# A change to a kernel

A Trainium2 kernel in Tile for eight cores. Each change is traced through the code before it is run; then its result is given, and at the end why.

## The inputs

From the reference program:

~~~python
kernel_name = 'mk_sandwich_d1_jaxref_r4_b49a8e'
~~~

The reference program's inputs, by name, type and shape, before any split over the cores:

~~~text
L0_attn_input_tensor: bfloat16 [8, 1024, 256]
L0_attn_Wx: bfloat16 [512, 256]
L0_attn_Wz: bfloat16 [512, 256]
L0_attn_conv_w: bfloat16 [512, 1, 4]
L0_attn_conv_b: bfloat16 [512]
L0_attn_Wb: bfloat16 [512, 512]
L0_attn_Wc: bfloat16 [512, 512]
L0_attn_Wdt: bfloat16 [8, 512]
L0_attn_b_dt: bfloat16 [8]
L0_attn_log_a: bfloat16 [8]
L0_attn_d_param: bfloat16 [8]
L0_attn_gn_w: bfloat16 [512]
L0_attn_gn_b: bfloat16 [512]
L0_attn_Wout: bfloat16 [256, 512]
L0_ffn_w1: bfloat16 [1024, 256]
L0_ffn_b1: bfloat16 [1024]
L0_ffn_w2: bfloat16 [256, 1024]
L0_ffn_b2: bfloat16 [256]
~~~

## The kernel

This version passes the check below.

~~~python
import ml_dtypes
import numpy as np
import concourse.bass as bass
from concourse import mybir
from concourse.libnrt import PhysicalAddress, logical_to_physical_core_id
from concourse.replica_groups import get_dma_mask_from_physical
AF = mybir.ActivationFunctionType
OP = mybir.AluOpType
BF = mybir.dt.bfloat16
F32 = mybir.dt.float32
EPS = 1e-5
P = 128
def input_shard_spec():
    return {"L0_attn_input_tensor": (("core_a", "core_b", "hbm"), None, None)}
def _bc(ap, n):
    return ap.unsqueeze(len(ap.shape)).to_broadcast([*ap.shape, n])
def kernel(tc, ins, outs):
    nc = tc.nc
    out = outs[0]
    pe, dve, act, pool = nc.tensor, nc.vector, nc.scalar, nc.gpsimd
    x_in = ins["L0_attn_input_tensor"]
    Wx, Wz, Wb, Wc = (ins["L0_attn_" + n] for n in ("Wx", "Wz", "Wb", "Wc"))
    Wdt, Wout = ins["L0_attn_Wdt"], ins["L0_attn_Wout"]
    w1, w2 = ins["L0_ffn_w1"], ins["L0_ffn_w2"]
    xt = x_in[0].rearrange("(t p) d -> p t d", p=P)
    ii = np.arange(P)
    bf = ml_dtypes.bfloat16
    cf32 = np.zeros((P, 4, P), np.float32)
    cf32[:, 0] = ii[:, None] <= ii[None, :]
    cf32[:, 1] = ii[:, None] > ii[None, :]
    cf32[:, 2] = np.eye(P)
    cf32[:, 3] = (ii[:, None] // 64 == ii[None, :] // 64) / 64.0
    d_cf32 = nc.inline_tensor(cf32, name="c_f32")
    d_ident = nc.inline_tensor(np.eye(P).astype(bf), name="c_ident")
    cen = (np.eye(256) - 1.0 / 256).reshape(2, P, 256).transpose(1, 0, 2)
    d_cen = nc.inline_tensor(np.ascontiguousarray(cen).astype(bf), name="c_cen")
    rr = np.zeros((47, 4, 8, P), np.float32)
    for hp in range(4):
        rr[hp:12:4, hp] = 1.0
    for i in range(32):
        rr[15 + i, :, :, i::32] = 1.0
    d_rhs = nc.inline_tensor(rr.reshape(47, 4096).astype(bf), name="c_rhs")
    ll = np.ones((35, 8, 4, P), np.float32)
    for i in range(32):
        for b in range(4):
            ll[3 + i, :, b] = np.where(ii > 32 * b + i, -30000.0, 0.0)
    d_lhs = nc.inline_tensor(ll.reshape(35, 4096).astype(bf), name="c_lhs")
    with (
        tc.sbuf_pool(name="const", bufs=1) as cp,
        tc.sbuf_pool(name="work", bufs=2) as wp,
        tc.psum_pool(name="psA", bufs=4) as psA,
        tc.psum_pool(name="psY", bufs=2) as psY,
        tc.psum_pool(name="psS", bufs=2) as psS,
        tc.tile_pool(name="dram", bufs=1, space=bass.MemoryType.DRAM) as dp,
    ):
        def st(shape, dt, name):
            return cp.tile(shape, dt, name=name)
        def after(a, b):
            tc.add_manual_dep(a.ins, b.ins.name, mybir.DependencyInfo(mybir.DependencyClass.NoSync, mybir.DependencyReason.DATA), reason="order")
            return a
        ET = mybir.EngineType
        ssd_cm = tc.sbuf_pool(name="ssd", bufs=1)
        sp = ssd_cm.__enter__()
        x = st([P, 8, 256], BF, "x")
        ident = st([P, P], BF, "ident")
        cen = st([P, 2, 256], BF, "cen")
        cf = st([P, 4, P], F32, "cf")
        cw = st([P, 4, 4], BF, "cw")
        cb = st([P, 4], BF, "cb")
        wdt_n = st([8, 512], BF, "wdt_n")
        won = st([P, 2, 512], BF, "won")
        dpar = st([P, 4], BF, "dpar")
        loga = st([P, 8], BF, "loga")
        bdt = st([P, 8], BF, "bdt")
        gnw = st([P, 4], BF, "gnw")
        gnb = st([P, 4], BF, "gnb")
        b1 = st([P, 8], BF, "b1")
        b2 = st([1, 256], BF, "b2")
        w2n = st([P, 2, 1024], BF, "w2n")
        for q in range(4):
            (nc.scalar if q % 2 else nc.sync).dma_start(out=x[:, 2 * q:2 * q + 2, :], in_=xt[:, 2 * q:2 * q + 2, :])
        nc.gpsimd.dma_start(out=ident[:], in_=d_ident[:, :])
        lnt = nc.scalar.preload_act_table_set("natural_log_exp_and_others")
        nc.gpsimd.dma_start(out=cw[:], in_=ins["L0_attn_conv_w"][:, :, :].rearrange("(c p) o k -> p c (o k)", p=P))
        nc.gpsimd.dma_start(out=cb[:], in_=ins["L0_attn_conv_b"][:].rearrange("(c p) -> p c", p=P))
        for hh in range(2):
            nc.gpsimd.dma_start(out=dpar[hh * 64:(hh + 1) * 64, :], in_=ins["L0_attn_d_param"][:].rearrange("(a b) -> b a", b=2)[hh:hh + 1, :].to_broadcast([64, 4]))
        nc.gpsimd.dma_start(out=wdt_n[:], in_=Wdt[:, :])
        def load_T(w, rows, cols, name, eng):
            t = st([P, cols // P, rows], BF, name)
            for k in range(cols // P):
                eng.dma_start_transpose(out=t[:, k, :], in_=w[:, k * P:(k + 1) * P])
            return t
        wxT = load_T(Wx, 512, 256, "wxT", nc.sync)
        wzT = load_T(Wz, 512, 256, "wzT", nc.sync)
        rhsD = sp.tile([P, 4, 8, P], BF, name="rhsD")
        lhsD = sp.tile([P, 8, 4, P], BF, name="lhsD")
        nc.sync.dma_start(out=cf[:], in_=d_cf32[:, :, :])
        nc.sync.dma_start(out=bdt[:], in_=ins["L0_attn_b_dt"][:].unsqueeze(0).to_broadcast([P, 8]))
        nc.sync.dma_start(out=loga[:], in_=ins["L0_attn_log_a"][:].unsqueeze(0).to_broadcast([P, 8]))
        wbT = load_T(Wb, 512, 512, "wbT", nc.sync)
        wcT = load_T(Wc, 512, 512, "wcT", nc.sync)
        for hh in range(2):
            nc.sync.dma_start(out=rhsD[hh * 64:hh * 64 + 47, :, :, :].rearrange("p h c i -> p (h c i)"), in_=d_rhs[:, :])
            nc.sync.dma_start(out=lhsD[hh * 64 + 12:hh * 64 + 47, :, :, :].rearrange("p c b j -> p (c b j)"), in_=d_lhs[:, :])
        nc.sync.dma_start(out=cen[:], in_=d_cen[:, :, :])
        nc.sync.dma_start(out=won[:], in_=Wout[:, :].rearrange("(t p) k -> p t k", p=P))
        w1T = load_T(w1, 1024, 256, "w1T", nc.sync)
        nc.sync.dma_start(out=w2n[:], in_=w2[:, :].rearrange("(t p) k -> p t k", p=P))
        nc.sync.dma_start(out=gnw[:], in_=ins["L0_attn_gn_w"][:].rearrange("(c p) -> p c", p=P))
        nc.sync.dma_start(out=gnb[:], in_=ins["L0_attn_gn_b"][:].rearrange("(c p) -> p c", p=P))
        nc.sync.dma_start(out=b1[:], in_=ins["L0_ffn_b1"][:].rearrange("(c p) -> p c", p=P))
        nc.sync.dma_start(out=b2[:], in_=ins["L0_ffn_b2"][:].unsqueeze(0))
        tri, ups, idf, blk = (cf[:, i, :] for i in range(4))
        zt = st([P, 512], BF, "zt")
        dve.memset(zt[:], 0.0)
        xp = st([P, 4, 1028], BF, "xp")
        dve.memset(xp[:, :, 0:4], 0.0)
        mhalf = st([P, 8], F32, "mhalf")
        pool.memset(mhalf[:], -0.5)
        ones_bf = st([P, P], BF, "ones_bf")
        onesf = st([P, P], F32, "onesf")
        def warm(n, behind=None):
            psw = psS.tile([P, 512], F32, name="pss")
            for i in range(n):
                w = pe.matmul(psw[:], lhsT=zt[:, 0:P], rhs=zt[:], start=True, stop=True)
                if behind is not None:
                    after(w, behind)
        warm(10)
        def rstd(o, v, s=1.0):
            if s == 1.0:
                pool.tensor_scalar(out=o, in0=v, scalar1=EPS, scalar2=None, op0=OP.add)
            else:
                pool.tensor_scalar(out=o, in0=v, scalar1=s, scalar2=EPS, op0=OP.mult, op1=OP.add)
            pool.tensor_tensor(out=o, in0=o, in1=mhalf[:, 0:o.shape[-1]], op=OP.pow)
        def ln_stats(src, mv):
            bst = wp.tile([P, 6], F32, name="bst", bufs=4)
            dve.bn_stats(out=bst[:], in_=src)
            dve.bn_aggr(out=mv, in_=bst[:])
        xnT = st([P, 2, 1024], BF, "xnT")
        mv1 = st([P, 8, 2], F32, "mv1")
        rs1 = st([P, 8], F32, "rs1")
        xn = st([P, 8, 256], BF, "xn")
        cwf = st([P, 16], F32, "cwf")
        cbf = st([P, 4], F32, "cbf")
        dpf = st([P, 4], F32, "dpf")
        dg = st([P, 8, P], BF, "dg")
        dgd = st([P, 4, P], BF, "dgd")
        epst = st([P, 1], F32, "epst")
        dve.memset(epst[:], EPS)
        def ln1_stats(q):
            q2 = slice(2 * q, 2 * q + 2)
            bst = [wp.tile([P, 6], F32, name="bst", bufs=4) for _ in range(2)]
            for i in range(2):
                dve.bn_stats(out=bst[i][:], in_=x[:, 2 * q + i, :])
            for i in range(2):
                dve.bn_aggr(out=mv1[:, 2 * q + i, :], in_=bst[i][:])
            act.activation(out=rs1[:, q2], in_=mv1[:, q2, 1], func=AF.Ln, bias=epst[:])
            return act.activation(out=rs1[:, q2], in_=rs1[:, q2], func=AF.Exp, scale=-0.5)
        def ln1_apply(q):
            ps = psY.tile([P, 2, 256], BF, name="psy")
            for t in (2 * q, 2 * q + 1):
                dve.tensor_scalar(out=xn[:, t, :], in0=x[:, t, :], scalar1=mv1[:, t, 0:1], scalar2=rs1[:, t:t + 1], op0=OP.subtract, op1=OP.mult)
                for k in range(2):
                    pe.transpose(ps[:, k, (t % 2) * P:(t % 2 + 1) * P], xn[:, t, k * P:(k + 1) * P], ident[:])
            act.copy(out=xnT[:, :, q * 256:(q + 1) * 256], in_=ps[:])
        with tc.manual_schedule(engines={ET.Activation, ET.DVE}):
            ln1_stats(0)
            ln1_stats(1)
            ln1_apply(0)
            ln1_stats(2)
            ln1_apply(1)
            lnl = ln1_stats(3)
            ln1_apply(2)
            ln1_apply(3)
        after(nc.scalar.preload_act_table_set("silu_and_others"), lnl)
        pool.tensor_copy(cwf[:], cw[:].rearrange("p a b -> p (a b)"))
        pool.tensor_copy(cbf[:], cb[:])
        for i in range(8):
            pool.tensor_scalar(out=dg[:, i, :], in0=ident[:], scalar1=cwf[:, i:i + 1], scalar2=None, op0=OP.mult)
        pool.tensor_copy(dpf[:], dpar[:])
        for i in range(4):
            pool.tensor_scalar(out=dgd[:, i, :], in0=ident[:], scalar1=dpf[:, i:i + 1], scalar2=None, op0=OP.mult)
        pool.memset(ones_bf[:], 1.0)
        pool.memset(onesf[:], 1.0)
        sz = st([P, 4, 1024], BF, "sz")
        xc = st([P, 4, 1024], BF, "xc")
        def proj(wT, src, kk, m, n):
            ps = psA.tile([P, 512], F32, name="psa")
            for k in range(kk):
                pe.matmul(ps[:], lhsT=wT[:, k, m * P:(m + 1) * P], rhs=src[:, k, n * 512:(n + 1) * 512], start=k == 0, stop=k == kk - 1)
            return ps
        def conv_pe(m, n):
            ps = psA.tile([P, 512], F32, name="psa")
            for j in range(4):
                pe.matmul(ps[:], lhsT=dg[:, m * 4 + j, :], rhs=xp[:, m, 1 + j + n * 512:1 + j + (n + 1) * 512], start=j == 0, stop=j == 3)
            act.activation(out=xc[:, m, n * 512:(n + 1) * 512], in_=ps[:], func=AF.Silu, bias=cbf[:, m:m + 1])
        def conv_dve(m, n):
            acc = wp.tile([P, 512], F32, name="cacc", bufs=2)
            for j in range(4):
                src = xp[:, m, 1 + j + n * 512:1 + j + (n + 1) * 512]
                w = cwf[:, m * 4 + j:m * 4 + j + 1]
                if j == 0:
                    dve.tensor_scalar(out=acc[:], in0=src, scalar1=w, scalar2=None, op0=OP.mult)
                else:
                    dve.scalar_tensor_tensor(out=acc[:], in0=src, scalar=w, in1=acc[:], op0=OP.mult, op1=OP.add)
            return act.activation(out=xc[:, m, n * 512:(n + 1) * 512], in_=acc[:], func=AF.Silu, bias=cbf[:, m:m + 1])
        for n in range(2):
            for m in (2, 3, 0, 1):
                ps = proj(wxT, xnT, 2, m, n)
                (dve.tensor_copy if m >= 2 else act.copy)(out=xp[:, m, 4 + n * 512:4 + (n + 1) * 512], in_=ps[:])
        for n in range(2):
            for m in range(2):
                conv_pe(m, n)
            for m in (2, 3):
                last = conv_dve(m, n)
        for n in range(2):
            for m in range(4):
                ps = proj(wzT, xnT, 2, m, n)
                zl = act.activation(out=sz[:, m, n * 512:(n + 1) * 512], in_=ps[:], func=AF.Silu)
        wdtT = st([P, 4, 8], BF, "wdtT")
        pst = psS.tile([P, 4, 8], BF, name="pss")
        for k in range(4):
            pe.transpose(pst[:, k, :], wdt_n[:, k * P:(k + 1) * P], ident[0:8, 0:8])
        dve.tensor_copy(wdtT[:], pst[:])
        psd = psS.tile([P, 64], F32, name="pss")
        for c in range(8):
            for k in range(4):
                pe.matmul(psd[:, c * 8:(c + 1) * 8], lhsT=xc[:, k, c * P:(c + 1) * P], rhs=wdtT[:, k, :], start=k == 0, stop=k == 3)
        lnx = after(nc.scalar.preload_act_table_set("natural_log_exp_and_others"), last)
        after(lnx, zl)
        dtr = st([P, 2, 4, 8], F32, "dtr")
        for b in range(2):
            dve.tensor_tensor(out=dtr[:, b].rearrange("p a c -> p c a"), in0=psd[:].rearrange("p (c a b) -> p c a b", b=2, a=4)[:, :, :, b],
                              in1=bdt[:].rearrange("p (a b) -> p a b", b=2)[:, :, b].unsqueeze(1).to_broadcast([P, 8, 4]), op=OP.add)
        dts = st([P, 64], F32, "dts")
        dtf = dtr[:].rearrange("p b a c -> p (b a c)")
        sab = st([P, 64], F32, "sab")
        dve.scalar_tensor_tensor(out=sab[:], in0=dtf, scalar=-1.0, in1=dtf, op0=OP.mult, op1=OP.min)
        after(act.activation(out=sab[:], in_=sab[:], func=AF.Exp), lnx)
        act.activation(out=sab[:], in_=sab[:], func=AF.Ln, bias=1.0)
        dve.scalar_tensor_tensor(out=dts[:], in0=dtf, scalar=0.0, in1=sab[:], op0=OP.max, op1=OP.add)
        ea = st([P, 2, 4], F32, "ea")
        fe = act.activation(out=ea[:], in_=loga[:].rearrange("p (a b) -> p b a", b=2), func=AF.Exp)
        after(fe, lnx)
        dA = st([P, 2, 64], F32, "dA")
        ldt = st([P, 64], F32, "ldt")
        dve.tensor_scalar(out=ldt[:], in0=dts[:], scalar1=1e-30, scalar2=None, op0=OP.max)
        act.activation(out=ldt[:], in_=ldt[:], func=AF.Ln)
        for s in range(2):
            dve.scalar_tensor_tensor(out=dA[:, s].rearrange("p (h c) -> p h c", c=8), in0=dts[:].rearrange("p (h c) -> p h c", c=8), scalar=(-1.0, 1.0)[s],
                                     in1=_bc(ea[:].rearrange("p a b -> p (a b)"), 8), op0=OP.mult, op1=OP.mult)
        bT = st([P, 4, 1024], BF, "bT")
        cT = st([P, 4, 1024], BF, "cT")
        def evac(wT, dst, m):
            for n in range(2):
                ps = proj(wT, xc, 4, m, n)
                (dve.tensor_copy if n else act.copy)(out=dst[:, m, n * 512:(n + 1) * 512], in_=ps[:])
        evac(wbT, bT, 0)
        evac(wbT, bT, 1)
        psc = psS.tile([P, 4, P], F32, name="pss")
        pe.matmul(psc[0:64, 0, :], lhsT=dA[:, 0], rhs=tri, start=True, stop=True)
        pe.matmul(psc[0:64, 1, :], lhsT=dA[:, 1], rhs=tri, start=True, stop=False)
        pe.matmul(psc[0:64, 1, :], lhsT=ldt[:], rhs=idf, start=False, stop=True)
        pe.matmul(psc[:, 2, 0:64], lhsT=ups, rhs=dA[:, 0], start=True, stop=False)
        pe.matmul(psc[:, 2, 0:64], lhsT=idf, rhs=ldt[:], start=False, stop=True)
        pe.matmul(psc[:, 3, 0:64], lhsT=onesf[:], rhs=dA[:, 0], start=True, stop=True)
        ecum = st([64, P], BF, "ecum")
        act.activation(out=ecum[:], in_=psc[0:64, 0, :], func=AF.Exp)
        escr = dp.tile([2, 4096], BF, name="escr")
        E = st([P, 4, 1024], BF, "E")
        spl = st([64, 3, P], BF, "spl")
        spn = st([64, 3, 4, P], BF, "spn")
        rem = st([64, 2, P], F32, "rem")
        def split(o, v, rm):
            n = o.shape[2] if len(o.shape) == 4 else 0
            w = (lambda a: a.unsqueeze(1).to_broadcast([64, n, P])) if n else (lambda a: a)
            f = (lambda r: o[:, r, 0]) if n else (lambda r: o[:, r])
            dve.tensor_copy(o[:, 0], w(v))
            dve.tensor_tensor(out=rm, in0=v, in1=f(0), op=OP.subtract)
            dve.tensor_copy(o[:, 1], w(rm))
            dve.tensor_tensor(out=rm, in0=rm, in1=f(1), op=OP.subtract)
            dve.tensor_copy(o[:, 2], w(rm))
        split(spl[:], psc[0:64, 0, :], rem[:, 0])
        split(spn[:], psc[0:64, 1, :], rem[:, 1])
        nc.sync.dma_start(out=escr[:].rearrange("b (h i) -> (b h) i", i=P), in_=ecum[:])
        for hh in range(2):
            for r in range(3):
                nc.sync.dma_start(out=rhsD[hh * 64 + 12 + r:hh * 64 + 13 + r, :, :, :].rearrange("o h c i -> o (h c i)"), in_=spl[hh * 32:(hh + 1) * 32, r, :])
            if hh == 0:
                for b in range(2):
                    nc.sync.dma_start(out=E[b * 64:(b + 1) * 64, :, :].rearrange("p a t -> p (a t)"), in_=escr[b:b + 1, :].to_broadcast([64, 4096]))
        for hh in range(2):
            for r in range(3):
                nc.gpsimd.dma_start(out=lhsD[hh * 64 + 4 * r:hh * 64 + 4 * r + 4, :, :, :].rearrange("p c b j -> p c (b j)"), in_=spn[hh * 32:(hh + 1) * 32, r, :, :].rearrange("p b j -> p (b j)"))
        wdec = st([P, 2, 4, 8], F32, "wdec")
        act.activation(out=wdec[:].rearrange("p b a c -> p (b a c)"), in_=psc[:, 2, 0:64], func=AF.Exp)
        cdec = st([P, 2, 4, 8], F32, "cdec")
        act.activation(out=cdec[:].rearrange("p b a c -> p (b a c)"), in_=psc[:, 3, 0:64], func=AF.Exp)
        cdh = st([P, 4, 8], F32, "cdh")
        for hh in range(2):
            pool.tensor_copy(cdh[hh * 64:(hh + 1) * 64, :, :], cdec[hh * 64:(hh + 1) * 64, hh, :, :])
        evac(wbT, bT, 2)
        evac(wbT, bT, 3)
        w1s = st([P, 2, 1024], BF, "w1s")
        w2s = st([P, 8, 256], BF, "w2s")
        woc = st([P, 4, 256], BF, "woc")
        al2 = st([P, 2], F32, "al2")
        cm = st([P, 2, 256], BF, "cm")
        def wprep(i):
            if i < 4:
                k, s = i // 2, i % 2
                if s == 0:
                    act.activation(out=w1s[:, k, :], in_=w1T[:, k, :], func=AF.Sign)
                else:
                    act.activation(out=w1T[:, k, :], in_=w1T[:, k, :], func=AF.Abs)
            elif i < 6:
                k = i - 4
                act.activation(out=w2s[:, 4 * k:4 * k + 4, :].rearrange("p a b -> p (a b)"), in_=w2n[:, k, :], func=AF.Abs, accum_out=al2[:, k:k + 1])
            else:
                k = i - 6
                act.activation(out=w2n[:, k, :], in_=w2n[:, k, :], func=AF.Sign)
        def centre_wo():
            for j in range(2):
                ps = psY.tile([P, 2, 256], F32, name="psy")
                for i in range(2):
                    k = 2 * j + i
                    for d in range(2):
                        pe.matmul(ps[:, i, :], lhsT=won[:, d, k * P:(k + 1) * P], rhs=cen[:, d, :], start=d == 0, stop=d == 1)
                act.copy(out=woc[:, 2 * j:2 * j + 2, :], in_=ps[:])
        xtk = sp.tile([P, 8, 512], BF, name="xtk")
        bw = sp.tile([P, 8, 512], BF, name="bw")
        ct = E
        def tok_major(c):
            pst = psY.tile([P, 2, 512], BF, name="psy")
            for k in range(4):
                pe.transpose(pst[:, 0, k * P:(k + 1) * P], xc[:, k, c * P:(c + 1) * P], ident[:])
            for k in range(4):
                pe.transpose(pst[:, 1, k * P:(k + 1) * P], bT[:, k, c * P:(c + 1) * P], ident[:])
            act.copy(out=xtk[:, c, :], in_=pst[:, 0, :])
            for b in range(2):
                dve.tensor_tensor(out=bw[:, c, :].rearrange("p (a b q) -> p a b q", b=2, q=64)[:, :, b], in0=pst[:, 1, :].rearrange("p (a b q) -> p a b q", b=2, q=64)[:, :, b],
                                  in1=_bc(wdec[:, b, :, c], 64), op=OP.mult)
        def ct_part(m):
            dve.tensor_tensor(out=ct[:, m, :], in0=cT[:, m, :], in1=E[:, m, :], op=OP.mult)
        y = st([P, 4, 1024], BF, "y")
        ysz = st([P, 4, 1024], BF, "ysz")
        yst = st([P, 4, 3, 6], F32, "yst")
        def decay(c):
            if c > 7:
                return None
            pd = [psA.tile([P, 4, P], F32, name="psa") for g in range(2)]
            for b in range(4):
                for g in range(2):
                    hs = slice(g * 64, g * 64 + 47)
                    pe.matmul(pd[g][:, :, 32 * b:32 * b + 32], lhsT=lhsD[hs, c, b, :], rhs=rhsD[hs, :, c, 32 * b:32 * b + 32], start=True, stop=True)
            ls = []
            for g in range(2):
                l = wp.tile([P, 4, P], BF, name="L", bufs=4)
                act.activation(out=l[:], in_=pd[g][:], func=AF.Exp)
                ls.append(l)
            return ls
        def scores(c):
            if c > 7:
                return None
            cs = slice(c * P, (c + 1) * P)
            ps = [psA.tile([P, 4, P], F32, name="psa") for g in range(2)]
            for hp in range(4):
                for g in range(2):
                    hs = slice(g * 64, (g + 1) * 64)
                    pe.matmul(ps[g][:, hp, :], lhsT=bT[hs, hp, cs], rhs=cT[hs, hp, cs], start=True, stop=True)
            return ps
        def masked(ps, ls):
            if ps is None:
                return None
            Ms = []
            for g in range(2):
                m = wp.tile([P, 4, P], BF, name="M", bufs=4)
                dve.tensor_tensor(out=m[:], in0=ps[g][:], in1=ls[g][:], op=OP.mult)
                Ms.append(m)
            return Ms
        def state_in(c):
            if c > 6:
                return None
            pss = psS.tile([P, 4, 64], F32, name="pss")
            for hp in range(4):
                for hh in range(2):
                    hq = slice(hp * P + hh * 64, hp * P + (hh + 1) * 64)
                    pe.matmul(pss[hh * 64:(hh + 1) * 64, hp, :], lhsT=bw[:, c, hq], rhs=xtk[:, c, hq], start=True, stop=True)
            return pss
        order = tc.manual_schedule(engines={ET.PE, ET.DVE, ET.Activation})
        order.__enter__()
        for m in range(4):
            evac(wcT, cT, m)
            if m == 3:
                L0 = decay(0)
            tok_major(2 * m)
            if m == 3:
                ps0 = scores(0)
                M = masked(ps0, L0)
                Ln = decay(1)
            elif m:
                ct_part(m - 1)
            if m < 3:
                wprep(m)
            tok_major(2 * m + 1)
        ct_part(2)
        ct_part(3)
        S = None
        for c in range(8):
            cs = slice(c * P, (c + 1) * P)
            Lnn = decay(c + 2)
            pss = state_in(c)
            psn = scores(c + 1)
            if c < 7:
                Sn = wp.tile([P, 4, 64], BF, name="Sn", bufs=3)
                if S is None:
                    dve.tensor_copy(Sn[:], pss[:])
                else:
                    tmp = wp.tile([P, 4, 64], F32, name="stmp")
                    pool.tensor_tensor(out=tmp[:], in0=S[:], in1=_bc(cdh[:, :, c], 64), op=OP.mult)
                    dve.tensor_tensor(out=Sn[:], in0=tmp[:], in1=pss[:], op=OP.add)
            psy = psY.tile([P, 4, P], F32, name="psy")
            for hp in range(4):
                for hh in range(2):
                    hq = slice(hp * P + hh * 64, hp * P + (hh + 1) * 64)
                    pe.matmul(psy[hh * 64:(hh + 1) * 64, hp, :], lhsT=xtk[:, c, hq], rhs=M[hh][:, hp, :], start=hp == 0, stop=False)
            for hp in range(4):
                pe.matmul(psy[:, hp, :], lhsT=dgd[:, hp, :], rhs=xc[:, hp, cs], start=False, stop=S is None and hp == 3)
            if S is not None:
                for hp in range(4):
                    for hh in range(2):
                        hs = slice(hh * 64, (hh + 1) * 64)
                        pe.matmul(psy[hs, hp, :], lhsT=S[hs, hp, :], rhs=ct[hs, hp, cs], start=False, stop=hp == 3)
            M, Ln = masked(psn, Ln), Lnn
            if c < 7:
                S = Sn
            act.copy(out=y[:, :, cs], in_=psy[:])
            pool.tensor_tensor(out=ysz[:, :, cs], in0=y[:, :, cs], in1=sz[:, :, cs], op=OP.mult)
            if c < 5:
                wprep(3 + c)
            if c == 5:
                for k in range(2):
                    dve.tensor_scalar(out=al2[:, k:k + 1], in0=al2[:, k:k + 1], scalar1=1.0 / 1024, scalar2=None, op0=OP.mult)
                for k in range(2):
                    dve.tensor_scalar(out=cm[:, k, :], in0=cen[:, k, :], scalar1=al2[:, k:k + 1], scalar2=None, op0=OP.mult)
            bns = {4: [(0, 0), (1, 0)], 5: [(2, 0), (3, 0)], 6: [(0, 1), (1, 1), (2, 1), (3, 1)], 7: [(0, 2), (1, 2), (2, 2), (3, 2)]}
            for hp, a in bns.get(c, ()):
                lo, hi = ((0, 512), (512, 896), (896, 1024))[a]
                dve.bn_stats(out=yst[:, hp, a, :], in_=psy[:, hp, :] if a == 2 else y[:, hp, lo:hi])
        centre_wo()
        ssd_cm.__exit__(None, None, None)
        ffn_cm = tc.sbuf_pool(name="ffn", bufs=1, reuse_waits="tile")
        fp = ffn_cm.__enter__()
        gmv = st([P, 4, 2], F32, "gmv")
        for hp in range(4):
            dve.bn_aggr(out=gmv[:, hp, :], in_=yst[:, hp, :, :].rearrange("p a b -> p (a b)"))
        gms = st([P, 4], F32, "gms")
        dve.tensor_tensor(out=gms[:], in0=gmv[:, :, 0], in1=gmv[:, :, 0], op=OP.mult)
        dve.tensor_tensor(out=gmv[:, :, 1], in0=gmv[:, :, 1], in1=gms[:], op=OP.add)
        psg = psS.tile([P, 4, 2], F32, name="pss")
        pe.matmul(psg[:].rearrange("p a b -> p (a b)"), lhsT=blk, rhs=gmv[:].rearrange("p a b -> p (a b)"), start=True, stop=True)
        w2p = []
        for j in range(4):
            ps = psA.tile([P, 2, 256], F32, name="psa")
            for i in range(2):
                k = 2 * j + i
                for d in range(2):
                    pe.matmul(ps[:, i, :], lhsT=w2n[:, d, k * P:(k + 1) * P], rhs=cm[:, d, :], start=d == 0, stop=d == 1)
            w2p.append(ps)
        psa1 = psS.tile([P, 8], F32, name="pss")
        for m in range(8):
            for k in range(2):
                pe.matmul(psa1[:, m:m + 1], lhsT=w1T[:, k, m * P:(m + 1) * P], rhs=ones_bf[:, 0:1], start=k == 0, stop=k == 1)
        gm = st([P, 4, 2], F32, "gm")
        dve.tensor_copy(gm[:], psg[:])
        gvar = st([P, 4], F32, "gvar")
        dve.tensor_tensor(out=gms[:], in0=gm[:, :, 0], in1=gm[:, :, 0], op=OP.mult)
        dve.tensor_tensor(out=gvar[:], in0=gm[:, :, 1], in1=gms[:], op=OP.subtract)
        dve.tensor_scalar(out=gvar[:], in0=gvar[:], scalar1=0.0, scalar2=EPS, op0=OP.max, op1=OP.add)
        act.activation(out=gvar[:], in_=gvar[:], func=AF.Ln)
        act.activation(out=gvar[:], in_=gvar[:], func=AF.Exp, scale=-0.5)
        for j in range(2):
            act.copy(out=w2s[:, 2 * j:2 * j + 2, :], in_=w2p[j][:])
        gsc = st([P, 4], F32, "gsc")
        gbi = st([P, 4], F32, "gbi")
        wos = st([P, 2, 4, 256], BF, "wos")
        al1 = st([P, 8], F32, "al1")
        dve.tensor_scalar(out=al1[:], in0=psa1[:], scalar1=1.0 / 256, scalar2=None, op0=OP.mult)
        dve.tensor_tensor(out=gsc[:], in0=gvar[:], in1=gnw[:], op=OP.mult)
        dve.tensor_tensor(out=gms[:], in0=gm[:, :, 0], in1=gsc[:], op=OP.mult)
        dve.tensor_scalar(out=wos[:, 0, 0, :], in0=woc[:, 0, :], scalar1=gsc[:, 0:1], scalar2=None, op0=OP.mult)
        dve.tensor_tensor(out=gbi[:], in0=gnb[:], in1=gms[:], op=OP.subtract)
        for k in range(1, 4):
            dve.tensor_scalar(out=wos[:, 0, k, :], in0=woc[:, k, :], scalar1=gsc[:, k:k + 1], scalar2=None, op0=OP.mult)
        for k in range(2):
            dve.tensor_scalar(out=wos[:, 1, k, :], in0=woc[:, k, :], scalar1=gbi[:, k:k + 1], scalar2=None, op0=OP.mult)
        for k in range(2, 4):
            act.activation(out=wos[:, 1, k, :], in_=woc[:, k, :], func=AF.Copy, scale=gbi[:, k:k + 1])
        for j in range(2, 4):
            act.copy(out=w2s[:, 2 * j:2 * j + 2, :], in_=w2p[j][:])
        order.__exit__(None, None, None)
        b1f = st([P, 8], F32, "b1f")
        pool.tensor_copy(b1f[:], b1[:])
        b2s = st([1, 1], F32, "b2s")
        b2c = st([1, 256], BF, "b2c")
        dve.tensor_reduce(out=b2s[:], in_=b2[:], op=OP.add, axis=mybir.AxisListType.X)
        dve.tensor_scalar(out=b2s[:], in0=b2s[:], scalar1=1.0 / 256, scalar2=None, op0=OP.mult)
        dve.tensor_scalar(out=b2c[:], in0=b2[:], scalar1=b2s[:], scalar2=None, op0=OP.subtract)
        x1 = st([P, 8, 256], BF, "x1")
        x2T = xn[:].rearrange("p (a t) d -> p a (t d)", a=2)
        hT = st([P, 8, 1024], BF, "hT")
        yo = xnT[:].rearrange("p a (t d) -> p (a t) d", d=256)
        land = fp.tile([P, 8, 8, 256], BF, name="land")
        sq2 = st([P, 8], F32, "sq2")
        rs2 = st([P, 8], F32, "rs2")
        mv3 = st([P, 8, 2], F32, "mv3")
        rs3 = st([P, 8], F32, "rs3")
        mv4 = st([P, 8, 2], F32, "mv4")
        rs4 = st([P, 8], F32, "rs4")
        ot = out[0].rearrange("(t p) d -> p t d", p=P)
        lnexp = []
        def rstd_act(o, v, s):
            act.activation(out=o, in_=v, func=AF.Ln, bias=epst[:], scale=s)
            lnexp.append(act.activation(out=o, in_=o, func=AF.Exp, scale=-0.5))
        def rstd2(q, o, v, s):
            if q < 2:
                rstd_act(o, v, s)
            else:
                rstd(o, v, s)
        def attn_out(q):
            ts = (2 * q, 2 * q + 1)
            q2 = slice(2 * q, 2 * q + 2)
            ps = psA.tile([P, 2, 256], F32, name="psa")
            for i, t in enumerate(ts):
                for s, src in ((0, ysz), (1, sz)):
                    for k in range(4):
                        pe.matmul(ps[:, i, :], lhsT=src[:, k, t * P:(t + 1) * P], rhs=wos[:, s, k, :], start=s == 0 and k == 0, stop=s == 1 and k == 3)
            yield
            for i, t in enumerate(ts):
                jk = wp.tile([P, 256], BF, name="jk")
                act.activation(out=jk[:], in_=ps[:, i, :], func=AF.Square, accum_out=sq2[:, t:t + 1])
            rstd2(q, rs2[:, q2], sq2[:, q2], 1.0 / 256)
            yield
            for i, t in enumerate(ts):
                dve.scalar_tensor_tensor(out=x1[:, t, :], in0=ps[:, i, :], scalar=rs2[:, t:t + 1], in1=x[:, t, :], op0=OP.mult, op1=OP.add)
            for i, t in enumerate(ts):
                ln_stats(x1[:, t, :], mv3[:, t, :])
            rstd2(q, rs3[:, q2], mv3[:, q2, 1], 1.0)
            yield
            x2 = wp.tile([P, 2, 256], BF, name="x2", bufs=3)
            pt = psY.tile([P, 2, 256], BF, name="psy")
            for i, t in enumerate(ts):
                dve.tensor_scalar(out=x2[:, i, :], in0=x1[:, t, :], scalar1=mv3[:, t, 0:1], scalar2=rs3[:, t:t + 1], op0=OP.subtract, op1=OP.mult)
                for k in range(2):
                    pe.transpose(pt[:, k, i * P:(i + 1) * P], x2[:, i, k * P:(k + 1) * P], ident[:])
            act.copy(out=x2T[:, :, q * 256:(q + 1) * 256], in_=pt[:])
            yield
        def ffn(n):
            ns = slice(n * 512, (n + 1) * 512)
            pool_, nm = ((psS, "pss"), (psY, "psy"))[n]
            acc = [pool_.tile([P, 2, 256], F32, name=nm) for _ in range(2)]
            for a in acc:
                pe.matmul(a[:], lhsT=ones_bf[0:1, :], rhs=b2c[:].unsqueeze(1).to_broadcast([1, 2, 256]), start=True, stop=False)
            def second(m):
                for j in range(2):
                    for i in range(2):
                        t = 4 * n + 2 * j + i
                        pe.matmul(acc[j][:, i, :], lhsT=hT[:, m, t * P:(t + 1) * P], rhs=w2s[:, m, :], start=False, stop=i == 1 and m == 7)
            for m in range(8):
                ps = proj(w1s, x2T, 2, m, n)
                ge = act.activation(out=hT[:, m, ns], in_=ps[:], func=AF.Gelu, scale=al1[:, m:m + 1], bias=b1f[:, m:m + 1])
                if m >= 2:
                    second(m - 2)
            second(6)
            second(7)
            if n == 1:
                after(nc.scalar.preload_act_table_set("natural_log_exp_and_others"), ge)
            for j in range(2):
                q = 2 * n + j
                q2 = slice(2 * q, 2 * q + 2)
                if q == 3:
                    for i in range(2):
                        t = 2 * q + i
                        jk = wp.tile([P, 256], BF, name="jk")
                        act.activation(out=jk[:], in_=acc[j][:, i, :], func=AF.Square, accum_out=sq2[:, t:t + 1])
                    rstd_act(rs4[:, q2], sq2[:, q2], 1.0 / 256)
                else:
                    for i in range(2):
                        ln_stats(acc[j][:, i, :], mv4[:, 2 * q + i, :])
                    if n == 0:
                        rstd(rs4[:, q2], mv4[:, q2, 1])
                    else:
                        rstd_act(rs4[:, q2], mv4[:, q2, 1], 1.0)
            for j in range(2):
                for i in range(2):
                    t = 4 * n + 2 * j + i
                    dve.scalar_tensor_tensor(out=yo[:, t, :], in0=acc[j][:, i, :], scalar=rs4[:, t:t + 1], in1=x1[:, t, :], op0=OP.mult, op1=OP.add)
        def run(*gens):
            live = []
            pend = list(gens)
            while live or pend:
                if pend:
                    live.append(pend.pop(0))
                for g in list(live):
                    if next(g, "end") == "end":
                        live.remove(g)
        run(attn_out(0), attn_out(1), attn_out(2), attn_out(3))
        after(nc.scalar.preload_act_table_set("gelu_and_others"), lnexp[-1])
        ffn(0)
        ffn(1)
        with tc.collective(replica_groups=[list(range(8))], shared_outs=[land[:]], sems=4) as cc:
            for arm in tc.SwitchCoreId([ET.Pool, ET.SP]):
                lg = int(arm.logical)
                r = lg % 8
                def phys(k):
                    return logical_to_physical_core_id(k, arm.node_id_4)
                if r:
                    tgt = PhysicalAddress.from_phys(phys(lg - r), node_id=arm.node_id_4)
                    mask = get_dma_mask_from_physical(phys(lg), phys(lg - r))
                    for gi in range(4):
                        gs = slice(2 * gi, 2 * gi + 2)
                        cc.remote_dma(land[:, r, gs, :], yo[:, gs, :], remote_sem=cc.sems[gi], pid=tgt.pnc, routing_id=tgt.rid, dma_engine_mask=mask)
                else:
                    cc.wait_entry_barrier(synchronizes=[land[:]])
                    n = sum(bin(get_dma_mask_from_physical(phys(lg + k), phys(lg))).count("1") for k in range(1, 8))
                    for gi in range(4):
                        gs = slice(2 * gi, 2 * gi + 2)
                        nc.sync.dma_start(out=ot[:, gs, :], in_=yo[:, gs, :])
                        cc.wait_inc(cc.sems[gi], n, acquire=[land[:, :, gs, :]])
                        for t in (2 * gi, 2 * gi + 1):
                            nc.sync.dma_start(out=out[1:8, :, :].rearrange("k (t p) d -> p k t d", p=P)[:, :, t, :], in_=land[:, 1:8, t, :])
        ffn_cm.__exit__(None, None, None)
~~~

## The check

Each version is built for the chip and then run in the instruction-level simulator with its race detector on. The run must end, and the outputs must be finite and agree with the reference within bounds. A version can fail by a data race, a semaphore race, a deadlock, NaN or inf, wrong values, a read of memory that it has not written, or a refusal by the build. The simulator fills memory that was never written with NaN and refuses most reads of bytes that still belong to an earlier tile. Tile gives a tile its slot at its first write; tiles of one tag take their slots in the order in which the code first writes them, while other ready work may be reordered; a deadlock over slots is found when the kernel is built.

## Change 1, to the kernel above

~~~diff
--- before.py
+++ after.py
@@ -313,7 +313,7 @@
                 if s == 0:
                     act.activation(out=w1s[:, k, :], in_=w1T[:, k, :], func=AF.Sign)
                 else:
-                    act.activation(out=w1T[:, k, :], in_=w1T[:, k, :], func=AF.Abs)
+                    pool.scalar_tensor_tensor(out=w1T[:, k, :], in0=w1T[:, k, :], scalar=-1.0, in1=w1T[:, k, :], op0=OP.mult, op1=OP.max)
             elif i < 6:
                 k = i - 4
                 act.activation(out=w2s[:, 4 * k:4 * k + 4, :].rearrange("p a b -> p (a b)"), in_=w2n[:, k, :], func=AF.Abs, accum_out=al2[:, k:k + 1])
@@ -328,6 +328,8 @@
                     for d in range(2):
                         pe.matmul(ps[:, i, :], lhsT=won[:, d, k * P:(k + 1) * P], rhs=cen[:, d, :], start=d == 0, stop=d == 1)
                 act.copy(out=woc[:, 2 * j:2 * j + 2, :], in_=ps[:])
+        for i in range(4):
+            wprep(i)
         xtk = sp.tile([P, 8, 512], BF, name="xtk")
         bw = sp.tile([P, 8, 512], BF, name="bw")
         ct = E
@@ -342,7 +344,7 @@
                 dve.tensor_tensor(out=bw[:, c, :].rearrange("p (a b q) -> p a b q", b=2, q=64)[:, :, b], in0=pst[:, 1, :].rearrange("p (a b q) -> p a b q", b=2, q=64)[:, :, b],
                                   in1=_bc(wdec[:, b, :, c], 64), op=OP.mult)
         def ct_part(m):
-            dve.tensor_tensor(out=ct[:, m, :], in0=cT[:, m, :], in1=E[:, m, :], op=OP.mult)
+            pool.tensor_tensor(out=ct[:, m, :], in0=cT[:, m, :], in1=E[:, m, :], op=OP.mult)
         y = st([P, 4, 1024], BF, "y")
         ysz = st([P, 4, 1024], BF, "ysz")
         yst = st([P, 4, 3, 6], F32, "yst")
@@ -392,6 +394,7 @@
         order.__enter__()
         for m in range(4):
             evac(wcT, cT, m)
+            ct_part(m)
             if m == 3:
                 L0 = decay(0)
             tok_major(2 * m)
@@ -399,13 +402,9 @@
                 ps0 = scores(0)
                 M = masked(ps0, L0)
                 Ln = decay(1)
-            elif m:
-                ct_part(m - 1)
             if m < 3:
-                wprep(m)
+                wprep(4 + m)
             tok_major(2 * m + 1)
-        ct_part(2)
-        ct_part(3)
         S = None
         for c in range(8):
             cs = slice(c * P, (c + 1) * P)
@@ -437,8 +436,8 @@
                 S = Sn
             act.copy(out=y[:, :, cs], in_=psy[:])
             pool.tensor_tensor(out=ysz[:, :, cs], in0=y[:, :, cs], in1=sz[:, :, cs], op=OP.mult)
-            if c < 5:
-                wprep(3 + c)
+            if c == 2:
+                wprep(7)
             if c == 5:
                 for k in range(2):
                     dve.tensor_scalar(out=al2[:, k:k + 1], in0=al2[:, k:k + 1], scalar1=1.0 / 1024, scalar2=None, op0=OP.mult)
~~~

### Trace

1. The diff, hunk by hunk.
- Hunk 1: in `wprep`, odd i below 4 moves Abs of `w1T[:, k, :]` from ScalarE to GpSimd, as `scalar_tensor_tensor` with (w·-1) max w, in place on [128, 1024] bf16.
- Hunk 2: `wprep(0)` to `wprep(3)` are now written after `centre_wo` is defined, before the `order` block.
- Hunk 3: `ct_part` moves from VectorE to GpSimd. It reads `cT` and `E` and writes `ct`, which is `E`.
- Hunks 4 and 5: `ct_part(m)` follows `evac(wcT, cT, m)` directly. The older calls go, and `wprep(m)` becomes `wprep(4 + m)`.
- Hunk 6: `if c < 5: wprep(3 + c)` becomes `if c == 2: wprep(7)`.
- No tile shape, tag, PSUM bank or explicit semaphore changes.

2. Is every `wprep` index still run exactly once, in a valid order? Before the change, m = 0, 1, 2 gave 0, 1, 2 and c = 0..4 gave 3..7. Now 0..3 run in the new loop, m = 0, 1, 2 give 4, 5, 6, and c = 2 gives 7. That is eight calls, none repeated and none missing.

3. Sign must read `w1T` before Abs replaces it. i = 0 has k = 0, s = 0 and writes `w1s[:, 0, :]` from raw `w1T[:, 0, :]`. i = 1 replaces `w1T[:, 0, :]`. i = 2 and i = 3 do the same for k = 1. The two halves now sit on different engines, ScalarE then GpSimd. Both operands are slices of the Tile tile `w1T`, so the write-after-read edge comes from its access history and becomes a semaphore wait. The sign cannot be taken from an absolute value.

4. Does Abs finish before its consumer? `psa1` is built by `lhsT=w1T[:, k, m * P:(m + 1) * P]`, written after the c loop. That is a read after a GpSimd write of the same tile, again a tracked edge. The first writer of `w1T` is the `load_T` transpose, traced much earlier, so no unwritten bytes are read.

5. Are the numbers the same? For x = -0.25, x·-1 = 0.25 and max(0.25, -0.25) = 0.25. For x = 0.25 the max of -0.25 and 0.25 is 0.25. The bf16 input is representable in the result, so nothing rounds. `al1` then scales the same column sums by 1/256.

6. Is the new GpSimd instruction legal? All operands are SBUF bf16 of one shape, starting at partition 0, and the scalar is an immediate. No PSUM is touched, which GpSimd could not reach. Output and in-place inputs coincide element for element, and each Q7 core serves its own 16 partitions. In the printed code, however, `scalar_tensor_tensor` appears only on `dve`. GpSimd is seen with `tensor_scalar`, `tensor_tensor`, `tensor_copy` and `memset`. The Trainium skill does not say whether GpSimd accepts the three-operand form. The point stays open as a build risk; no printed line shows a refusal.

7. The Sign calls of `wprep(0)` and `wprep(2)` now lie outside `order`, so the scheduler may put them elsewhere among ScalarE work. Could they run under a table set without Sign? The source writes them after `lnx`, and they may move near the silu phase. The Trainium skill, on activation LUTs, describes cheap functions as filler in every set and says that the back end places a load before an activation that needs one. Sign is not in its named filler list, but a missing set would cost a load, not a wrong result.

8. `w2n` and `al2`: i = 4 writes `w2s[:, 0:4]` and `al2[:, 0:1]` from raw `w2n[:, 0, :]`; i = 5 does k = 1. i = 6 then takes Sign of k = 0 in place, and i = 7 Sign of k = 1 at c = 2. Abs precedes Sign for each k, so `al2` sums magnitudes either way. The scaling `al2 * 1/1024` is at c = 5, after both. `w2p` reads `w2n` after the loop, and `w2s` receives its final content from `act.copy` only after that.

9. `ct_part` by hand. At m = 0, `evac(wcT, cT, 0)` writes `cT[:, 0, 0:512]` by `act.copy` and `cT[:, 0, 512:1024]` by `dve.tensor_copy`; then GpSimd multiplies `cT[:, 0, :]` by `E[:, 0, :]` into the same place. m = 1, m = 2 and m = 3 cover the other slices. Four calls replace the old four (0 and 1 from the `elif`, then 2 and 3). `E` was filled by two broadcast DMAs from `escr`, traced earlier, so the read follows a tracked write.

10. Does any consumer need raw `E` or see `ct` early? `scores` reads `cT`, not `ct`. The first `ct` read is at c = 1: `rhs=ct[hs, hp, cs]`, since `S is None` at c = 0. That PE read waits on the GpSimd write through the tile history.

11. Could the fixed PE, DVE and Activation order deadlock with GpSimd? `order` excludes Pool. `ct_part(m)` needs the `evac` copies and the `E` DMAs, whose source `ecum` and `escr` precede `order`. Abs needs only Sign and the weight load. GpSimd also holds the `lhsD` DMAs, which need `spn` from the earlier `split`, and `cdh`, which needs `cdec`. None of these needs a PE instruction that itself waits on `ct`. At c = 1 the `stmp` multiply needs `Sn` of c = 0, made before any `ct` read. No cycle appears.

12. Slots: no PSUM tile moves in first-write order, because neither `wprep` nor `ct_part` allocates one. The `psa`, `psy`, `pss`, `L`, `M` and `stmp` sequences stand as before. VectorE and GpSimd share an SBUF port pair, which may stall one of them; that costs time, not ordering.

13. Next Pool neighbours: `cdh` copies, then Abs, then `ct_part`, then `stmp` and `ysz`. No adjacent pair reads partitions that another Q7 core wrote, since every operand keeps its partition.

14. Weighing: the data paths are all tile-tracked, each call runs once, and values are unchanged. The riskiest new access is the in-place Abs on `w1T` against Sign on another engine, closed by Tile's dependence on the slice that `act.activation(out=w1s[:, k, :], in_=w1T[:, k, :], func=AF.Sign)` reads. The remaining doubt is a build refusal of `pool.scalar_tensor_tensor`, which no printed line decides. The forecast is a pass, with H as the main alternative.

Verdict before the run: it passes the check (chance of passing: 60 in 100).

### Result

The version was refused by the build.

~~~text
ValueError: I-565: Engine Pool is invalid for TensorScalarPtr instruction. Must be DVE. A scalar_tensor_tensor runs only on the Vector engine (DVE), and the compiler refuses the program. Use nc.vector.scalar_tensor_tensor
~~~

## Why change 1 failed

Another version passed the same check. Against the failing version:

~~~diff
--- before.py
+++ after.py
@@ -313,7 +313,7 @@
                 if s == 0:
                     act.activation(out=w1s[:, k, :], in_=w1T[:, k, :], func=AF.Sign)
                 else:
-                    pool.scalar_tensor_tensor(out=w1T[:, k, :], in0=w1T[:, k, :], scalar=-1.0, in1=w1T[:, k, :], op0=OP.mult, op1=OP.max)
+                    pool.tensor_tensor(out=w1T[:, k, :], in0=w1T[:, k, :], in1=w1s[:, k, :], op=OP.mult)
             elif i < 6:
                 k = i - 4
                 act.activation(out=w2s[:, 4 * k:4 * k + 4, :].rearrange("p a b -> p (a b)"), in_=w2n[:, k, :], func=AF.Abs, accum_out=al2[:, k:k + 1])
~~~

The fault is one instruction on the wrong engine. In `wprep`, change 1 replaced `act.activation(... func=AF.Abs)` with `pool.scalar_tensor_tensor(out=w1T[:, k, :], in0=w1T[:, k, :], scalar=-1.0, in1=w1T[:, k, :], op0=OP.mult, op1=OP.max)`. The new loop `for i in range(4): wprep(i)` emits it at i = 1 and i = 3. The message names it a TensorScalarPtr instruction on engine Pool and states the deciding rule: a `scalar_tensor_tensor` runs only on DVE. That rule comes from the message. Shapes, dtypes and addresses play no part, and the build stops before any ordering or value is tested.

The repair's hunk 1 writes `pool.tensor_tensor(out=w1T[:, k, :], in0=w1T[:, k, :], in1=w1s[:, k, :], op=OP.mult)`, a two-tensor form that the passing kernel already issues on Pool, for `ysz` for instance. This cures the refusal. It also keeps the value: `w1s[:, k, :]` holds the Sign of the same slice, written at i = 0 or i = 2, so w·sign(w) = |w|, and a zero weight stays zero. The Pool read of `w1s` follows the ScalarE write through Tile's tracked dependence.

On a chip. The build refuses this version, so no program exists and nothing reaches a chip.

The trace in hindsight. Step 6 reached the deciding line and left it undecided: it noted that "`scalar_tensor_tensor` appears only on `dve`" and then that "no printed line shows a refusal". Absence of a refusal was taken as leave to build. Step 14 kept this as the main alternative yet forecast a pass. The printed code pointed the other way: all six existing call sites, in `conv_dve`, `sab`, `dts`, `dA`, `attn_out` and `ffn`, use `dve`, while Pool gets `tensor_scalar`, `tensor_tensor`, `tensor_copy` and `memset`. That is evidence, not proof; the rule itself had to be known.

Step 13 is too loose in another way. It lists `stmp` and `ysz` after `ct_part` as if Pool kept code order, but `order` names only `ET.PE, ET.DVE, ET.Activation`, so Pool work may be reordered. Its reason, that every operand keeps its partition, also fails for `cdh`: the second copy starts at partition 64, and the Q7 cores are counted from an operand's start partition, so the cores that write partitions 64 to 127 are not the ones that read them in `stmp`, which starts at partition 0. Only a wait, not the layout, orders that pair. Steps 2 and 3, the count of eight `wprep` calls and Sign before Abs, agree with the code.

To carry over. When a change moves an operation to another engine, check that the engine accepts that instruction form: the build refuses `scalar_tensor_tensor` on Pool, although the passing kernel issues `tensor_scalar` and `tensor_tensor` there.
